# A change to a kernel

A Trainium2 kernel in raw Bass. Each change is traced through the code before it is run; then its result is given, and at the end why.

## The inputs

From the reference program:

~~~python
kernel_name = 'mk_cond_seq_d2_seqx_r8_b1f871'
~~~

The reference program's inputs, by name, type and shape:

~~~text
x: float32 [2, 512, 128]
cond_1024: float32 [2, 128]
L0_cond_norm1_w: float32 [128]
L0_cond_film1_w: float32 [128, 256]
L0_cond_film1_b: float32 [256]
L0_cond_q_w: float32 [128, 128]
L0_cond_q_b: float32 [128]
L0_cond_k_w: float32 [128, 128]
L0_cond_k_b: float32 [128]
L0_cond_v_w: float32 [128, 128]
L0_cond_v_b: float32 [128]
L0_cond_proj_w: float32 [128, 128]
L0_cond_proj_b: float32 [128]
L0_cond_norm2_w: float32 [128]
L0_cond_film2_w: float32 [128, 256]
L0_cond_film2_b: float32 [256]
L0_cond_mlp_w1: float32 [128, 512]
L0_cond_mlp_b1: float32 [512]
L0_cond_mlp_w2: float32 [512, 128]
L0_cond_mlp_b2: float32 [128]
L1_cond_W_ada: float32 [128, 128]
L1_cond_b_ada: float32 [128]
L1_cond_ln1_g: float32 [128]
L1_cond_ln1_b: float32 [128]
L1_cond_Wqkv: float32 [3072, 128]
L1_cond_qn_g: float32 [64]
L1_cond_qn_b: float32 [64]
L1_cond_kn_g: float32 [64]
L1_cond_kn_b: float32 [64]
L1_cond_Wout: float32 [128, 1024]
L1_cond_mlp_g: float32 [128]
L1_cond_mlp_b: float32 [128]
L1_cond_Wgate: float32 [8, 128]
L1_cond_fc1s: float32 [8, 512, 128]
L1_cond_b1s: float32 [8, 512]
L1_cond_fc2s: float32 [8, 128, 512]
L1_cond_b2s: float32 [8, 128]
~~~

## The kernel

This version passes the check below. Parts that the changes do not touch are left out, as marked.

~~~python
from contextlib import ExitStack
import concourse.bass as bass
from concourse import mybir
P = 128
F32 = mybir.dt.float32
F32R = mybir.dt.float32r
BF16 = mybir.dt.bfloat16
I32 = mybir.dt.int32
ALU = mybir.AluOpType
ACT = mybir.ActivationFunctionType
AX = mybir.AxisListType.X
BYTES = {F32: 4, F32R: 4, BF16: 2, I32: 4}
ROWS = {}
for _name, _n in (("cond", 2), ("norm1_w", 1), ("film1_b", 2), ("q_b", 1), ("k_b", 1), ("norm2_w", 1),
                  ("film2_b", 2), ("mlp_b1", 4), ("b_ada", 1), ("ln1_g", 1), ("ln1_b", 1), ("kq_g", 1),
                  ("kq_b", 1), ("mlp_g", 1), ("mlp_b", 1), ("b1s", 32)):
    ROWS[_name] = (sum(n for _, n in ROWS.values()), _n)
NROWS = sum(n for _, n in ROWS.values())
EARLY = ROWS["norm2_w"][0]
def wait(eng, semaphore, value):
    if isinstance(value, int) and value <= 0:
        return
    eng.wait_ge(semaphore, value)
def spread(ap, shape):
    return ap.unsqueeze(len(shape) - 1).to_broadcast(shape)
def film_attention_then_expert_choice(
# ... lines 27 to 30 left out
    B, N, D = x.shape
    TOK = B * N
    TC = TOK // P
    NC = N // P
    HD = qn_g.shape[0]
    H = Wqkv.shape[0] // 3 // HD
    WC = Wqkv.shape[0] // P
    KC = H * HD // P
    HID = mlp_w1.shape[1]
    HC = HID // P
    E, DD, _ = fc1s.shape
    CAP = TOK // E
    DC = DD // P
    UNITS = H * B
    PER = 4
    STEPS = UNITS // PER
    EPS0, EPS1 = 1e-6, 1e-5
    BITS = 30
    DIGIT = 3
    CANDS = (1 << DIGIT) - 1
    DIGITS = BITS // DIGIT
    NOWHERE = 255.0
    assert D == P and CAP == P and B == 2 and NC == 4 and HD == 64 and HC == DC == 4 and E == 8
    ctx = ExitStack()
    with ctx:
        class Area:
            def __init__(self, start):
                self.at = start
            def __call__(self, name, shape, dt=F32):
                size = BYTES[dt]
                for n in shape[1:]:
                    size *= n
                t = nc.alloc_sbuf_tensor_at(name, shape, dt, offset=self.at)
                self.at += (size + 31) // 32 * 32
                return t
        def sem(name):
            return ctx.enter_context(nc.semaphore(name))
        pair0 = ctx.enter_context(nc.psum_tensor("pair0", [P, 2, 512], F32))
        bank = [pair0[:, 0, :], pair0[:, 1, :]]
        bank += [ctx.enter_context(nc.psum_tensor(f"bank{i}", [P, 512], F32)) for i in range(2, 6)]
        pair = ctx.enter_context(nc.psum_tensor("pair", [P, 2, 512], F32))
# ... lines 72 to 107 left out
        p0 = early("p0", [P, 2, N])
        pT0 = early("pT0", [P, 2, NC, P])
        soft0 = early("soft0", [P, TC, 3])
        film1 = early("film1", [P, 2 * D])
        film2 = early("film2", [P, 2 * D])
        wq0 = early("wq0", [P, D])
        wk0 = early("wk0", [P, D])
        wv0 = early("wv0", [P, D])
        wp0 = early("wp0", [P, D])
        w10 = early("w10", [P, HID])
        w20 = early("w20", [P, HC, D])
        wada = early("wada", [P, D])
        wada_T = early("wada_T", [P, D])
        wgate = early("wgate", [E, D])
        vb0 = early("vb0", [P, D])
        pb0 = early("pb0", [P, D])
        mb0 = early("mb0", [P, D])
        wout = early("wout", [P, H * HD])
        w_all = early("w_all", [P, H, 2 * HD + D])
        wmean = early("wmean", [P, H, 2])
        experts = Area(fc_start)
        fc1_raw = experts("fc1_raw", [P, E, DC, D])
        fc2_raw = experts("fc2_raw", [P, E, DD])
        fc1_T = experts("fc1_T", [P, E, DD])
        fc2_T = experts("fc2_T", [P, E, DC, D])
        b2_all = experts("b2_all", [P, E, D])
        loop = Area(max(early.at, experts.at))
        wqkv_raw = Area(loop.at)("wqkv_raw", [P, WC, D])
        w_start = loop.at
        w_hi = loop("w_hi", [P, H, 2 * HD + D], F32R)
        w_lo = loop("w_lo", [P, H, 2 * HD + D], F32R)
        loop2_start = loop.at
        qk_sq = loop("qk_sq", [P, NC, 2, HD])
        qk_ss = loop("qk_ss", [P, NC, 2])
        qk_ms = loop("qk_ms", [P, NC, 2])
        qk_rstd = loop("qk_rstd", [P, NC, 2])
        qk_n = loop("qk_n", [P, 2, NC, 2, HD])
        v_new = loop("v_new", [P, 2, NC, D])
        v_s = loop("v_s", [P, PER, NC, D])
        kq32 = loop("kq32", [P, 2, N // 2])
        q_s = loop("q_s", [P, 2, 2, N], F32R)
        k_s = loop("k_s", [P, 2, 2, N], F32R)
        lows = loop("lows", [P, 2, 2, N], F32R)
        negmax = loop("negmax", [P, 4])
        probs = loop("probs", [P, 2, N])
        probs_T = loop("probs_T", [P, 2, NC, P])
        row_sum = loop("row_sum", [P, 2, NC])
        o_rec = loop("o_rec", [P, NC])
        moe = Area(loop2_start)
        moe2 = Area(w_start)
        onehot = moe("onehot", [P, TC, E, CAP], F32R)
        onehot_T = moe("onehot_T", [P, E, TOK], F32R)
        tn = moe2("tn", [P, TC, D])
        tn_hi = moe2("tn_hi", [P, TC, D], F32R)
        tn_lo = moe2("tn_lo", [P, TC, D], F32R)
        xa_T = moe2("xa_T", [P, TOK])
        tn_sq = moe2("tn_sq", [P, TC, D])
        y_hi = Area(area_start)("y_hi", [P, E, D], F32R)
        y_lo = Area(area_start + 4 * E * D)("y_lo", [P, E, D], F32R)
        y_sum = Area(area_start + 8 * E * D)("y_sum", [P, 2, D])
        final = Area(area_start + 12 * E * D)("final", [P, TC, D])
        sum_T = Area(area_start + 16 * E * D)("sum_T", [P, TOK])
        xg = moe("xg", [P, E, CAP])
        ug = moe("ug", [P, 2, DC, CAP])
        gate = moe("gate", [P, TC, E])
        gate_x = moe("gate_x", [P, TC, E])
        gate_m = moe("gate_m", [P, 2, TC])
        gate_r = moe("gate_r", [P, TC, E, 2], F32R)
        at_least = moe("at_least", [P, TC, CANDS, E], BF16)
        above = moe("above", [P, TC, E], BF16)
        ties = moe("ties", [P, TC, E], BF16)
        taken = moe("taken", [P, TC, E], BF16)
        rank = moe("rank", [P, TC, E])
        slot_of = moe("slot_of", [P, TC, E])
        need = moe("need", [P, E])
        thr = moe("thr", [P, E], I32)
        digit = moe("digit", [P, E], I32)
        cand = moe("cand", [P, CANDS, E], I32)
        next_offset = moe("next_offset", [P, CANDS, E], I32)
        hit = moe("hit", [P, CANDS, E])
        next_base = moe("next_base", [P, CANDS, E], I32)
        offset = moe("offset", [P, 2, CANDS, E])
        w_rows = Area(area_start + 20 * E * D)("w_rows", [E, 2, N])
        w_slot = moe("w_slot", [P, E])
        early_in, late_in, film1_in, film2_in, wada_in, x_loaded, qkv_in, bcast_in, mlp_in, wqkv_in, wout_in, fc_in = (
            sem(n) for n in ("early_in", "late_in", "film1_in", "film2_in", "wada_in", "x_loaded", "qkv_in", "bcast_in", "mlp_in",
                             "wqkv_in", "wout_in", "fc_in"))
        proj_in = sem("proj_in")
        consts = sem("consts")
        act_step, dve_step, pool_step = sem("act_step"), sem("dve_step"), sem("pool_step")
        cols_T, cols_ready, cond_exp, silu_ready, film1_done, ada_done, affine_ready = (
# ... lines 199 to 212 left out
        qkv_done, sq_done, ss_done, rstd_done, normed, v_taken, v_placed = (
            sem(n) for n in ("qkv_done", "sq_done", "ss_done", "rstd_done", "normed", "v_taken", "v_placed"))
        kqT_done, kq_affine, highs_done, lows_done, q_hi_moved, split_done, o_normed = (
            sem(n) for n in ("kqT_done", "kq_affine", "highs_done", "lows_done", "q_hi_moved", "split_done",
                             "o_normed"))
        o_rec_done = sem("o_rec_done")
# ... lines 219 to 239 left out
        def in_banks(p):
            two = pair0 if isinstance(p, int) and p == 1 else pair
            return two[:, :, :].rearrange("p a (c w) -> p (a c) w", c=2)
        def piece_at(t, p_in, lo=0, hi=P):
            half = p_in % 2 * (N // 2)
            return t[lo:hi, p_in // 2 % 2, :, half:half + N // 2]
        def group_unused(p, p_in):
            return 4 * (p - 2) if p_in % 2 == 0 else 4 * (p - 3)
        def attended(b):
            return UNITS - (B - 1 - b) * PER // B
        POOL_HEADS = H * 3 // 4
        QK_BANKS, WOUT_BANKS, V_BANKS = 2 * KC // 4, KC // 4, H // 4
        W_BANKS = QK_BANKS + WOUT_BANKS + V_BANKS
        def col(name, i=0):
            return cols[:, ROWS[name][0] + i:ROWS[name][0] + i + 1]
# ... lines 255 to 264 left out
        for name, halves in (("kq_g", (kn_g, qn_g)), ("kq_b", (kn_b, qn_b))):
            r = late_at(name)
            for half, v in enumerate(halves):
                late_loads.append((late_rows[r:r + 1, half * HD:half * HD + HD], v.rearrange("(a d) -> a d", a=1)))
        block = ctx.enter_context(nc.Block())
        @block.sync
        def _(sp):
            for dst, src in early_loads:
                sp.dma_start(dst, src).then_inc(early_in, 16)
            sp.dma_start(film1[:, :], film1_w).then_inc(film1_in, 16)
            for t, src in ((wq0, q_w), (wk0, k_w), (wv0, v_w)):
                sp.dma_start(t[:, :], src).then_inc(qkv_in, 16)
            for t, src in ((vb0, v_b), (pb0, proj_b), (mb0, mlp_b2)):
                sp.dma_start(t[:, :], src.rearrange("(a d) -> a d", a=1).to_broadcast([P, D]))\
                  .then_inc(bcast_in, 16)
            sp.dma_start(wada[:, :], W_ada).then_inc(wada_in, 16)
            for dst, src in late_loads:
                sp.dma_start(dst, src).then_inc(late_in, 16)
            sp.dma_start(film2[:, :], film2_w).then_inc(film2_in, 16)
            sp.dma_start(wp0[:, :], proj_w).then_inc(proj_in, 16)
            sp.dma_start(w10[:, :], mlp_w1).then_inc(mlp_in, 16)
            sp.dma_start(w20[:, :, :], mlp_w2.rearrange("(c p) d -> p c d", p=P)).then_inc(mlp_in, 16)
            sp.dma_start(wout[:, :], Wout).then_inc(wout_in, 16)
            sp.dma_start(wgate[:, :], Wgate).then_inc(wout_in, 16)
            sp.wait_ge(qkv_done, 1)
            sp.wait_ge(h_split, 2)
            sp.wait_ge(w_split, 3)
            sp.dma_start(fc1_raw[:, :, :, :], fc1s.rearrange("e (c p) d -> p e c d", p=P)).then_inc(fc_in, 16)
            sp.dma_start(fc2_raw[:, :, :], fc2s.rearrange("e d h -> d e h")).then_inc(fc_in, 16)
            sp.dma_start(b2_all[:, :, :], b2s.unsqueeze(0).to_broadcast([P, E, D])).then_inc(fc_in, 16)
            for half in range(2):
                sp.wait_ge(final_ready, half + 1)
                sp.dma_start(out[half].rearrange("(c p) d -> p c d", p=P),
                             final[:, half * NC:half * NC + NC, :]).then_inc(stored, 16)
            sp.wait_ge(stored, 32)
        @block.gpsimd
        def _(pool):
            steps = [0]
            def link(ins):
                steps[0] += 1
                ins.then_inc(pool_step, 1)
                pool.wait_ge(pool_step, steps[0])
            link(pool.memset(ident[:, :], 0.0))
            pool.affine_select(out=ident[:, :], in_=ident[:, :], compare_op=ALU.not_equal, fill=1.0, base=0,
                               pattern=[[-1, P]], channel_multiplier=1).then_inc(consts, 1)
            pool.memset(minus_half[:, :], -0.5).then_inc(consts, 1)
            link(pool.memset(ones_bf[:, :], 1.0))
            pool.affine_select(out=before_bf[:, :], in_=ones_bf[:, :], compare_op=ALU.is_gt, fill=0.0, base=0,
                               pattern=[[1, P]], channel_multiplier=-1).then_inc(consts, 1)
            pool.iota(iota_row[:, :], [[1, P]], base=0, channel_multiplier=0,
                      allow_small_or_imprecise_dtypes=True).then_inc(consts, 1)
            pool.wait_ge(consts, 2)
            def norm_scale(k, b, eps):
                pool.wait_ge(norm_ss, 2 * k + b + 1)
                at = slice(b * NC, b * NC + NC)
                link(pool.tensor_scalar(meansq[:, at], sumsq[:, at], 1.0 / D, eps, ALU.mult, ALU.add))
                pool.tensor_tensor(rstd[:, at], meansq[:, at], minus_half[:, at], ALU.pow).then_inc(norm_rstd, 1)
            norm_scale(0, 0, EPS0)
            norm_scale(0, 1, EPS0)
            pool.wait_ge(x_loaded, 16)
            pool.wait_ge(bcast_in, 48)
            pool.wait_ge(norm_done, 2)
            bias = lambda t: t[:, :].unsqueeze(1).to_broadcast([P, TC, D])
            pool.tensor_tensor(x_in[:, :, :], x_in[:, :, :], bias(pb0), ALU.add).then_inc(xpb_ready, 1)
            norm_scale(1, 0, EPS0)
            norm_scale(1, 1, EPS0)
            pool.wait_ge(norm_done, 4)
            pool.tensor_tensor(x_mid[:, :, :], x_mid[:, :, :], bias(mb0), ALU.add).then_inc(xmb_ready, 1)
            pool.wait_ge(w_summed, 1)
            for t in range(2):
                at = slice(t * HD, t * HD + HD)
                last = pool.tensor_tensor(w_all[:, :, at], w_all[:, :, at],
                                          spread(wmean[:, :, t], [P, H, HD]), ALU.add)
            last.then_inc(w_centred, 1)
            pool.wait_ge(w_centred, 2)
            def weights_low(lo, hi):
                pool.tensor_tensor(w_lo[:, lo:hi, :], w_all[:, lo:hi, :], w_hi[:, lo:hi, :].bitcast(F32),
                                   ALU.subtract).then_inc(w_split, 1)
            weights_low(0, POOL_HEADS // 2)
            norm_scale(2, 0, EPS1)
            weights_low(POOL_HEADS // 2, POOL_HEADS)
            norm_scale(2, 1, EPS1)
            def piece_scale(p, lows_before):
                wait(pool, ss_done, p + 1)
                wait(pool, normed, p)
                wait(pool, lows_done, lows_before)
                pool.tensor_tensor(qk_rstd[:, :, :].rearrange("p c t -> p (c t)"),
                                   qk_ms[:, :, :].rearrange("p c t -> p (c t)"),
                                   minus_half[:, 0:2 * NC], ALU.pow).then_inc(rstd_done, 1)
            def piece_low(p, p_in, scales_before):
                wait(pool, highs_done, p + 1)
                wait(pool, rstd_done, scales_before)
                wait(pool, scores_done, group_unused(p, p_in))
                pool.tensor_tensor(piece_at(lows, p_in), kq32[:, :, :], piece_at(k_s, p_in).bitcast(F32),
                                   ALU.subtract).then_inc(lows_done, 1)
            def body(i, last=False):
                for j in range(PER):
                    u = i * PER + j
                    if not (last and j >= PER - 3):
                        piece_scale(u + 3, u + 2)
                    if not (last and j >= PER - 2):
                        piece_low(u + 2, j + 2, UNITS if last else u + 4)
            piece_scale(0, 0)
            piece_scale(1, 0)
            piece_low(0, 0, 2)
            piece_low(1, 1, 2)
            piece_scale(2, 2)
            body(0)
            with pool.Fori(1, STEPS - 1) as i:
                body(i)
            body(STEPS - 1, last=True)
            for b in range(B):
                at = slice(b * NC, b * NC + NC)
                pool.wait_ge(tn_means, NC * (b + 1))
                pool.tensor_tensor(tn[:, at, :], x_att[:, at, :], spread(centre[:, at], [P, NC, D]), ALU.add)\
                    .then_inc(tn_centred, 1)
            pool.wait_ge(tn_ss, TC)
            link(pool.tensor_scalar(meansq[:, :], sumsq[:, :], 1.0 / D, EPS1, ALU.mult, ALU.add))
            link(pool.tensor_tensor(rstd[:, :], meansq[:, :], minus_half[:, :], ALU.pow))
            link(pool.tensor_tensor(tn[:, :, :], tn[:, :, :], spread(rstd[:, :], [P, TC, D]), ALU.mult))
            link(pool.tensor_copy(tn_hi[:, :, :], tn[:, :, :]))
            pool.tensor_tensor(tn_lo[:, :, :], tn[:, :, :], tn_hi[:, :, :].bitcast(F32), ALU.subtract)\
                .then_inc(tn_split, 1)
            pool.wait_ge(slots_ready, 1)
            for c in range(TC // 4 * 3, TC):
                for e in range(E):
                    last = pool.tensor_scalar(onehot[:, c, e, :], iota_row[:, :], slot_of[:, c, e:e + 1], None,
                                              ALU.is_equal)
                last.then_inc(hot_pool, 1)
        @block.scalar
        def _(act):
            act.dma_start(x_in[:, :, :], x.rearrange("b (c p) d -> p (b c) d", p=P)).then_inc(x_loaded, 16)
            act.dma_start(wqkv_raw[:, :, :], Wqkv.rearrange("(c p) d -> p c d", p=P)).then_inc(wqkv_in, 16)
            act.wait_ge(x_loaded, 16)
            def square(src, b):
                act.activation(sq0[:, b * NC:b * NC + NC, :], src[:, b * NC:b * NC + NC, :], ACT.Square)\
                   .then_inc(norm_sq, 1)
# ... lines 402 to 405 left out
            def into_h(k):
                act.wait_ge(norm_T, 2 * k + 1)
                if k < 2:
                    act.wait_ge(affine_ready, k + 1)
                act.activation(h_T[:, 0:N], bank[1][:, :], ACT.Identity, bias=affine[:, k, 1, 0:1],
                               scale=affine[:, k, 0, 0:1]).then_inc(h_act, 1)
# ... lines 412 to 416 left out
            def turned0(g):
                act.wait_ge(pT0_done, g + 1)
                wait(act, o0_done, g - 1)
                act.activation(pT0[:, g % 2, :, :].rearrange("p c n -> p (c n)"), bank[3 + g % 2][:, :],
                               ACT.Copy).then_inc(pT0_copied, 1)
# ... lines 422 to 433 left out
            def copy_weights(n):
                act.wait_ge(wT_done, n + 1)
                src = bank[5 + n % 3]
                if n < QK_BANKS:
                    t, h0 = (1, 0)[n * 4 // KC], n * 8 % H
                    act.activation(w_all[:, h0:h0 + 8, t * HD:t * HD + HD],
                                   src[:, :].rearrange("p (h d) -> p h d", d=HD), ACT.Copy)\
                       .then_inc(wT_copied, 1)
                elif n < QK_BANKS + WOUT_BANKS:
# ... lines 443 to 445 left out
                else:
                    m = n - QK_BANKS - WOUT_BANKS
                    h0 = m // 2 * 8
                    heads = w_all[:, h0:h0 + 8, 2 * HD:2 * HD + D].rearrange("p (k t) d -> p t k d", t=2)
                    act.activation(heads[:, m % 2, :, :],
                                   src[:, :].rearrange("p (h d) -> p h d", d=D), ACT.Copy)\
                       .then_inc(wT_copied, 1)
            for n in range(QK_BANKS + WOUT_BANKS):
                copy_weights(n)
            into_h(1)
            for n in range(B * HC):
                b, c = n // HC, n % HC
                act.wait_ge(u0_done, n + 1)
                act.activation(u0[:, c, b * N:b * N + N], bank[3 + n % 2][:, :], ACT.Gelu,
                               bias=col("mlp_b1", c)).then_inc(gelu0_done, 1)
                if n < V_BANKS:
                    copy_weights(QK_BANKS + WOUT_BANKS + n)
                if n == V_BANKS:
                    act.wait_ge(wT_done, W_BANKS + 1)
                    act.activation(wgate_T[:, :], bank[6][:, 0:E], ACT.Copy).then_inc(wT_copied, 1)
            act.wait_ge(norm_in, 1)
            square(xn, 0)
            act.wait_ge(consts, 2)
            act.activation(table_call[:, 0:1], minus_half[:, 0:1], ACT.Exp)
            into_h(2)
            act.wait_ge(norm_in, 2)
            square(xn, 1)
            def piece_in(p, p_in):
                wait(act, qkv_done, p + 1)
                wait(act, sq_summed, p)
                qkv = in_banks(p)
                act.activation(qk_sq[:, :, :, :].rearrange("p c t d -> p c (t d)"), qkv[:, :, 0:2 * HD],
                               ACT.Square).then_inc(sq_done, 1)
                wait(act, v_placed, p - 1)
                act.activation(v_new[:, p_in % 2, :, :], qkv[:, :, 2 * HD:2 * HD + D], ACT.Copy)\
                   .then_inc(v_taken, 1)
            def piece_place(p, p_in):
                wait(act, v_taken, p + 1)
                wait(act, pv_done, 4 * p - 8)
                heads, chunks = p_in // 2 % 2 * 2, p_in % 2 * 2
                act.activation(v_s[:, heads:heads + 2, chunks:chunks + 2, :],
                               v_new[:, p_in % 2, :, :].rearrange("p (c h) d -> p h c d", h=2), ACT.Copy)\
                   .then_inc(v_placed, 1)
            def piece_affine(p):
                wait(act, kqT_done, p + 1)
                wait(act, lows_done, p)
                act.activation(kq32[:, :, :].rearrange("p h n -> p (h n)"), bank[5][:, :], ACT.Identity,
                               bias=col("kq_b"), scale=col("kq_g")).then_inc(kq_affine, 1)
            def chunk_exp(g, u, c, j):
                wait(act, max_done, g + 1)
                if c == 0:
                    wait(act, o_rec_done, u - 1)
                wait(act, probsT_done, g - 1)
                act.activation(probs[:, c % 2, :], bank[c % 2][:, :], ACT.Exp, bias=negmax[:, c:c + 1],
                               accum_out=row_sum[:, j % 2, c:c + 1]).then_inc(exp_done, 1)
            def copy_probs(g, c):
                wait(act, probsT_done, g + 1)
                wait(act, pv_done, g - 1)
                act.activation(probs_T[:, c % 2, :, :].rearrange("p c n -> p (c n)"), bank[2 + c % 2][:, :],
                               ACT.Copy).then_inc(probs_copied, 1)
            def body(i, first=False, last=False):
                for j in range(PER):
                    u = i * PER + j
                    for c in range(NC):
                        g = u * NC + c
                        if c == 0 and not (last and j >= PER - 3):
                            piece_in(u + 3, j + 3)
                        if c == 1 and not (last and j >= PER - 2):
                            piece_affine(u + 2)
                        if not (first and j == 0 and c < 2):
                            copy_probs(g - 2, c)
                        chunk_exp(g, u, c, j)
                        if c == 3 and not (last and j >= PER - 2):
                            piece_place(u + 2, j + 2)
            piece_in(0, 0)
            piece_in(1, 1)
            piece_affine(0)
            piece_place(0, 0)
            piece_affine(1)
            piece_in(2, 2)
            piece_place(1, 1)
            body(0, first=True)
            with act.Fori(1, STEPS - 1) as i:
                body(i)
            body(STEPS - 1, last=True)
            copy_probs(UNITS * NC - 2, 0)
            copy_probs(UNITS * NC - 1, 1)
            for b in range(B):
# ... lines 534 to 548 left out
            for n in range(2 * E):
                act.wait_ge(fcT_done, n + 1)
                dst = fc1_T[:, n, :] if n < E else fc2_T[:, n - E, :, :].rearrange("p c d -> p (c d)")
                act.activation(dst, bank[1 + n % 4][:, :], ACT.Copy).then_inc(fcT_copied, 1)
            for c in range(TC):
                if c == TC - 1:
# ... lines 555 to 574 left out
        def _(dve):
            steps = [0]
            def link(ins):
                steps[0] += 1
                ins.then_inc(dve_step, 1)
                dve.wait_ge(dve_step, steps[0])
            def sum_squares(k, b):
                dve.wait_ge(norm_sq, 2 * k + b + 1)
                at = slice(b * NC, b * NC + NC)
                dve.tensor_reduce(sumsq[:, at], sq0[:, at, :], AX, ALU.add).then_inc(norm_ss, 1)
            def scaled(k, b, src):
                dve.wait_ge(norm_rstd, 2 * k + b + 1)
                at = slice(b * NC, b * NC + NC)
                dve.tensor_tensor(xn[:, at, :], src[:, at, :], spread(rstd[:, at], [P, NC, D]), ALU.mult)\
                   .then_inc(norm_done, 1)
            def into_h(k):
                dve.wait_ge(norm_T, 2 * k + 2)
                dve.tensor_scalar(h_T[:, N:TOK], bank[2][:, :], affine[:, k, 0, 1:2], affine[:, k, 1, 1:2],
                                  ALU.mult, ALU.add).then_inc(h_dve, 1)
# ... lines 594 to 602 left out
            def film_affine(k, film, fb, w):
                link(dve.tensor_scalar(affine[:, k, 0, :], film[:, 0:B], col(fb), 1.0, ALU.add, ALU.add))
                dve.tensor_scalar(affine[:, k, 0, :], affine[:, k, 0, :], col(w), None, ALU.mult)
                link(dve.tensor_scalar(affine[:, k, 1, :], film[:, B:2 * B], col(fb, 1), None, ALU.add))
# ... lines 607 to 610 left out
            def late_cols():
                dve.wait_ge(cols_T, 2)
                link(dve.tensor_copy(cols[:, EARLY:NROWS], bank[0][:, 0:NROWS - EARLY]))
                r = ROWS["kq_g"][0]
                dve.tensor_scalar(cols[HD:P, r:r + 2], cols[HD:P, r:r + 2], float(HD) ** -0.5, None, ALU.mult)
                dve.tensor_copy(wada_T[:, :], bank[0][:, P:2 * P]).then_inc(cols_ready, 1)
            def late_affine():
                dve.wait_ge(ada_done, 1)
                film_affine(1, bank[0], "film2_b", "norm2_w")
                for b in range(B):
                    dve.tensor_copy(affine[:, 2, 0, b:b + 1], col("ln1_g"))
                link(dve.tensor_scalar(affine[:, 2, 1, :], bank[0][:, 8:8 + B], col("b_ada"), col("ln1_b"),
                                       ALU.add, ALU.add))
                dve.tensor_copy(silu[:, 1, :], silu[:, 2, :]).then_inc(affine_ready, 1)
# ... lines 625 to 634 left out
            def attended0(b):
                dve.wait_ge(o0_done, NC * (b + 1))
                dve.tensor_copy(oT0[:, b * N:b * N + N], bank[5 + b][:, :]).then_inc(o0_copied, 1)
            def batch_out0(b):
                dve.wait_ge(proj0_done, b + 1)
                dve.wait_ge(xpb_ready, 1)
                dve.tensor_tensor(x_mid[:, b * NC:b * NC + NC, :], x_in[:, b * NC:b * NC + NC, :],
                                  bank[(7, 0)[b]][:, :].rearrange("p (c d) -> p c d", d=D), ALU.add)\
                   .then_inc(mid_ready, 1)
# ... lines 644 to 670 left out
            link(dve.tensor_reduce(wmean[:, :, :],
                                   w_all[:, :, 0:2 * HD].rearrange("p h (t d) -> p h t d", d=HD), AX, ALU.add, negate=True))
            dve.tensor_scalar(wmean[:, :, :], wmean[:, :, :], 1.0 / HD, None, ALU.mult).then_inc(w_summed, 1)
            dve.wait_ge(w_centred, 1)
            dve.wait_ge(wT_copied, W_BANKS)
            dve.tensor_copy(w_hi[:, :, :], w_all[:, :, :]).then_inc(w_centred, 1)
            def block_out(b):
                at = slice(b * NC, b * NC + NC)
                dve.wait_ge(y0_done, b + 1)
                dve.wait_ge(xmb_ready, 1)
                link(dve.tensor_tensor(x_att[:, at, :], x_mid[:, at, :],
                                       bank[(7, 0)[b]][:, :].rearrange("p (c d) -> p c d", d=D), ALU.add))
                link(dve.tensor_reduce(centre[:, at], x_att[:, at, :], AX, ALU.add, negate=True))
                link(dve.tensor_scalar(centre[:, at], centre[:, at], 1.0 / D, None, ALU.mult))
                dve.tensor_tensor(xn[:, at, :], x_att[:, at, :], spread(centre[:, at], [P, NC, D]), ALU.add)\
                   .then_inc(norm_in, 1)
            def split_h(b):
                at = slice(b * N, b * N + N)
                dve.wait_ge((h_act, h_dve)[b], 3)
                link(dve.tensor_copy(h_hi[:, at], h_T[:, at]))
                dve.tensor_tensor(h_lo[:, at], h_T[:, at], h_hi[:, at].bitcast(F32), ALU.subtract)\
                   .then_inc(h_split, 1)
            block_out(0)
            sum_squares(2, 0)
            rest = slice(POOL_HEADS, H)
            dve.wait_ge(w_centred, 2)
            dve.tensor_tensor(w_lo[:, rest, :], w_all[:, rest, :], w_hi[:, rest, :].bitcast(F32),
                              ALU.subtract).then_inc(w_split, 1)
            scaled(2, 0, xn)
            block_out(1)
            split_h(0)
            sum_squares(2, 1)
            def piece_ss(p):
                wait(dve, sq_done, p + 1)
                dve.tensor_reduce(qk_ss[:, :, :], qk_sq[:, :, :, :], AX, ALU.add).then_inc(sq_summed, 1)
                wait(dve, sq_summed, p + 1)
                wait(dve, rstd_done, p)
                dve.tensor_scalar(qk_ms[:, :, :], qk_ss[:, :, :], 1.0 / HD, EPS1, ALU.mult, ALU.add)\
                   .then_inc(ss_done, 1)
            def piece_norm(p, p_in):
                wait(dve, rstd_done, p + 1)
                wait(dve, v_taken, p + 1)
                wait(dve, kqT_done, p - 1)
                dve.tensor_tensor(qk_n[:, p_in % 2, :, :, :],
                                  in_banks(p)[:, :, 0:2 * HD].rearrange("p c (t d) -> p c t d", d=HD),
                                  spread(qk_rstd[:, :, :], [P, NC, 2, HD]), ALU.mult).then_inc(normed, 1)
            def piece_high(p, p_in):
                wait(dve, kq_affine, p + 1)
                wait(dve, scores_done, group_unused(p, p_in))
                dve.tensor_copy(piece_at(k_s, p_in), kq32[:, :, :]).then_inc(highs_done, 1)
                wait(dve, highs_done, p + 1)
                dve.tensor_copy(piece_at(q_s, p_in, 0, HD), piece_at(k_s, p_in, HD, P).bitcast(F32))\
                   .then_inc(q_hi_moved, 1)
            def piece_low(p, p_in):
                wait(dve, lows_done, p + 1)
                dve.tensor_copy(piece_at(q_s, p_in, HD, P), piece_at(lows, p_in, HD, P).bitcast(F32))
                wait(dve, q_hi_moved, p + 1)
                dve.tensor_copy(piece_at(k_s, p_in, HD, P), piece_at(k_s, p_in, 0, HD).bitcast(F32))\
                   .then_inc(split_done, 1)
            def chunk_max(g, s):
                wait(dve, scores_done, g + 1)
                dve.tensor_reduce(negmax[:, s:s + 1], bank[s % 2][:, :], AX, ALU.max, negate=True)\
                   .then_inc(max_done, 1)
            def unit_out(u, slot, b):
                o = bank[4][:, :].rearrange("p (c d) -> p c d", d=D)
                wait(dve, pv_done, 4 * u + 4)
                dve.reciprocal(o_rec[:, :], row_sum[:, slot, :]).then_inc(o_rec_done, 1)
                wait(dve, o_rec_done, u + 1)
                wait(dve, o_normed, u)
                for c in range(NC):
                    at = x_att[:, b * NC + c, :]
                    last = dve.scalar_tensor_tensor(out=at, in0=o[:, c, :], scalar=o_rec[:, c:c + 1], in1=at,
                                                    op0=ALU.mult, op1=ALU.add)
                last.then_inc(o_normed, 1)
            def body(i, first=False, last=False):
                for j in range(PER):
                    u = i * PER + j
                    for c in range(NC):
                        g = u * NC + c
                        if c == 3 and not (first and j == 0):
                            unit_out(u - 1, (j + 1) % 2, (j + 3) // 2 % 2)
                        chunk_max(g, c)
                        if c == 0 and not (last and j >= PER - 3):
                            piece_ss(u + 3)
                        if c == 1 and not (last and j >= PER - 2):
                            piece_high(u + 2, j + 2)
                        if c == 2 and not (last and j >= PER - 3):
                            piece_norm(u + 3, j + 3)
                        if c == 3 and not (last and j >= PER - 2):
                            piece_low(u + 2, j + 2)
            piece_ss(0)
            scaled(2, 1, xn)
            piece_norm(0, 0)
            piece_ss(1)
            into_h(2)
            split_h(1)
            piece_norm(1, 1)
            piece_high(0, 0)
# ... lines 769 to 788 left out
            link(dve.tensor_reduce(gate_m[:, 0, :], logits, AX, ALU.max))
            dve.tensor_tensor(gate_x[:, :, :], logits, spread(gate_m[:, 0, :], [P, TC, E]), ALU.subtract)\
               .then_inc(logits_sub, 1)
            dve.wait_ge(gate_exp, 1)
# ... lines 793 to 797 left out
            INITS, OPS = 1 + 2 * CANDS, 7
            def settle(n, slot):
                done = INITS + OPS * n
                dve.wait_ge(digit_step, done - 1)
                for half in range(2):
                    at = slice(half * NC, half * NC + NC)
                    dve.tensor_tensor(at_least[:, at, :, :],
                                      gate[:, at, :].unsqueeze(2).to_broadcast([P, NC, CANDS, E]),
                                      cand[:, :, :].bitcast(F32).unsqueeze(1).to_broadcast([P, NC, CANDS, E]),
                                      ALU.is_ge).then_inc(cmp_done, 1)
                dve.tensor_scalar(next_offset[:, :, :], offset[:, slot, :, :], 1.0 / (1 << DIGIT), None,
                                  ALU.mult).then_inc(digit_step, 1)
                dve.tensor_scalar(offset[:, 1 - slot, :, :], offset[:, slot, :, :], 1.0 / (1 << DIGIT), None,
                                  ALU.mult).then_inc(digit_step, 1)
                dve.wait_ge(digit_step, done + 1)
# ... lines 813 to 816 left out
                dve.scalar_tensor_tensor(out=hit[:, :, :], in0=counts, scalar=CAP - 0.5,
                                         in1=offset[:, slot, 0:1, :].to_broadcast([P, CANDS, E]),
                                         op0=ALU.is_ge, op1=ALU.mult).then_inc(digit_step, 1)
                dve.wait_ge(digit_step, done + 4)
# ... lines 821 to 828 left out
            with dve.Fori(0, DIGITS // 2) as m:
                for slot in range(2):
                    settle(2 * m + slot, slot)
            dve.wait_ge(digit_step, INITS + OPS * DIGITS)
            dve.tensor_tensor(above[:, :, :], gate[:, :, :], over(thr[:, :].bitcast(F32)), ALU.is_gt)\
# ... lines 834 to 836 left out
            link(dve.tensor_copy(gate_r[:, :, :, 0], gate[:, :, :]))
            dve.tensor_tensor(gate_r[:, :, :, 1], gate[:, :, :], gate_r[:, :, :, 0].bitcast(F32), ALU.subtract)\
               .then_inc(gate_split, 1)
            dve.wait_ge(ranks_done, 1)
# ... lines 841 to 859 left out
            def copy_weights(q):
                dve.wait_ge(w_rows_done, q + 1)
                dve.tensor_copy(w_rows[:, q, :], bank[7 - q][0:E, :]).then_inc(w_rows_copied, 1)
            def join_weights(q):
                at = 256 + E * E // 2 * q
                dve.wait_ge(wslot_done, q + 1)
                dve.tensor_reduce(w_slot[:, E // 2 * q:E // 2 * (q + 1)],
                                  bank[0][:, at:at + E // 2 * (E + 2)].rearrange("p (e k) -> p e k", k=E + 2)[:, :, 0:2],
                                  AX, ALU.add).then_inc(wslot_ready, 1)
                dve.wait_ge(wslot_ready, q + 1)
            copy_weights(0)
            for e in range(E):
# ... lines 872 to 876 left out
                dve.scalar_tensor_tensor(out=y_lo[:, e, :], in0=y_sum[:, e % 2, :], scalar=w_slot[:, e:e + 1],
                                         in1=y_hi[:, e, :].bitcast(F32), op0=ALU.mult, op1=ALU.subtract)\
                   .then_inc(y_ready, 1)
                if e == 1:
# ... lines 881 to 890 left out
        def _(pe):
            def turn4(dst, srcs):
                for n, s in enumerate(srcs):
                    last = pe.transpose(dst[:, n * P:n * P + P], s, ident[:, :])
                return last
            pe.wait_ge(consts, 1)
            pe.wait_ge(early_in, 16 * len(early_loads))
            pe.transpose(bank[0][:, 0:EARLY], early_rows[:, :], ident[0:EARLY, 0:EARLY]).then_inc(cols_T, 1)
            pe.wait_ge(cols_ready, 1)
            pe.wait_ge(film1_in, 16)
            def film_products(dst, w):
                for part in range(2):
                    last = pe.matmul(dst[:, B * part:B * part + B], w[:, part * D:part * D + D],
                                     cols[:, 0:B], start=True, stop=True)
                return last
            film_products(bank[4], film1).then_inc(film1_done, 1)
            def late_turns():
                pe.wait_ge(late_in, 16 * len(late_loads))
                pe.wait_ge(wada_in, 16)
                pe.wait_ge(v0_ready, 2)
                pe.transpose(bank[0][:, 0:NROWS - EARLY], late_rows[:, :],
                             ident[0:NROWS - EARLY, 0:NROWS - EARLY])
                pe.transpose(bank[0][:, P:2 * P], wada[:, :], ident[:, :]).then_inc(cols_T, 1)
            def late_products():
                pe.wait_ge(cols_ready, 2)
                pe.wait_ge(film2_in, 16)
                pe.wait_ge(silu_ready, 1)
                film_products(bank[0], film2)
                pe.matmul(bank[0][:, 8:8 + B], wada_T[:, :], silu[:, 2, :], start=True, stop=True)\
                  .then_inc(ada_done, 1)
            def turn_norm(k, b):
                pe.wait_ge(norm_done, 2 * k + b + 1)
                turn4(bank[1 + b], [xn[:, b * NC + c, :] for c in range(NC)]).then_inc(norm_T, 1)
# ... lines 924 to 939 left out
            def scores0(g):
                b = g // NC
                pe.wait_ge(q0_ready, b + 1)
                pe.wait_ge(k0_ready, b + 1)
                wait(pe, exp0_done, g - 1)
                pe.matmul(bank[1 + g % 2][:, :], qT0[:, g * P:g * P + P], kT0[:, b * N:b * N + N],
                          start=True, stop=True).then_inc(s0_done, 1)
            def turn0(g):
                pe.wait_ge(p0_ready, g + 1)
                if g < 2:
                    pe.wait_ge(q0_ready, 2)
                wait(pe, pT0_copied, g - 1)
                turn4(bank[3 + g % 2], [p0[:, g % 2, c * P:c * P + P] for c in range(NC)]).then_inc(pT0_done, 1)
            def mix0(g):
                b, n = g // NC, g % NC
                pe.wait_ge(pT0_copied, g + 1)
                pe.wait_ge(v0_ready, b + 1)
                for c in range(NC):
                    last = pe.matmul(bank[5 + b][:, n * P:n * P + P], v0[:, b * NC + c, :],
                                     pT0[:, g % 2, c, :], start=(c == 0), stop=(c == NC - 1))
                last.then_inc(o0_done, 1)
            def proj0(b):
                pe.wait_ge(o0_copied, b + 1)
                pe.wait_ge(proj_in, 16)
                pe.wait_ge(affine_ready, 2)
                for c in range(NC):
                    last = pe.matmul(bank[(7, 0)[b]][:, c * D:c * D + D],
                                     oT0[:, (b * NC + c) * P:(b * NC + c + 1) * P], wp0[:, :],
                                     start=True, stop=True)
                last.then_inc(proj0_done, 1)
# ... lines 970 to 987 left out
            def make_weights(n):
                wait(pe, wT_copied, n - 2)
                dst = bank[5 + n % 3]
                if n < QK_BANKS:
                    last = turn4(dst, [wqkv_raw[:, 4 * n + c, :] for c in range(4)])
                elif n < QK_BANKS + WOUT_BANKS:
                    at = (n - QK_BANKS) * 4
                    last = turn4(dst, [wout[:, (at + c) * P:(at + c + 1) * P] for c in range(4)])
                else:
                    if n == QK_BANKS + WOUT_BANKS:
                        pe.wait_ge(wT_copied, QK_BANKS + WOUT_BANKS)
                    for k in range(4):
                        m = n - QK_BANKS - WOUT_BANKS
                        h = m // 2 * 8 + 2 * k + m % 2
                        part = slice(h % 2 * HD, h % 2 * HD + HD)
                        last = pe.matmul(dst[:, k * D:k * D + D], wqkv_raw[part, 2 * KC + h // 2, :],
                                         wout_T[part, h // 2, :], start=True, stop=True)
                last.then_inc(wT_done, 1)
# ... lines 1006 to 1011 left out
            def up0(n):
                b, c = n // HC, n % HC
                if n == HC:
                    pe.wait_ge(h_dve, 2)
                wait(pe, gelu0_done, n - 1)
                pe.matmul(bank[3 + n % 2][:, :], w10[:, c * P:c * P + P], h_T[:, b * N:b * N + N],
                          start=True, stop=True).then_inc(u0_done, 1)
            def down0(b):
                pe.wait_ge(gelu0_done, HC * (b + 1))
                pe.wait_ge(wT_copied, W_BANKS)
                pe.wait_ge(mid_ready, 2)
                for c in range(NC):
                    for k in range(HC):
                        last = pe.matmul(bank[(7, 0)[b]][:, c * D:c * D + D],
                                         u0[:, k, (b * NC + c) * P:(b * NC + c + 1) * P], w20[:, k, :],
                                         start=(k == 0), stop=(k == HC - 1))
                last.then_inc(y0_done, 1)
            for n in range(HC + 2):
                up0(n)
                if 1 <= n <= V_BANKS:
                    make_weights(QK_BANKS + WOUT_BANKS + n - 1)
            pe.wait_ge(wT_copied, W_BANKS)
            pe.transpose(bank[6][:, 0:E], wgate[:, :], ident[0:E, 0:E]).then_inc(wT_done, 1)
            down0(0)
            for n in range(HC + 2, 2 * HC):
                up0(n)
            down0(1)
            turn_norm(2, 0)
            pe.wait_ge(h_split, 1)
            pe.wait_ge(w_split, 3)
            pe.wait_ge(wT_copied, W_BANKS + 1)
            def project(p, p_in, head):
                if not (isinstance(p, int) and p == 1):
                    wait(pe, normed, p)
                    wait(pe, v_taken, p)
                for c in range(2):
                    at = (p_in // 2 % 2 * NC + p_in % 2 * 2 + c) * P
                    for n, (h_part, w_part) in enumerate(((h_hi, w_hi), (h_hi, w_lo), (h_lo, w_hi))):
                        last = pe.matmul((pair0 if isinstance(p, int) and p == 1 else pair)[:, c, :], h_part[:, at:at + P],
                                         w_part[:, bass.ds(head, 2), :].rearrange("p h w -> p (h w)"),
                                         start=(n == 0), stop=(n == 2))
                last.then_inc(qkv_done, 1)
            def turn_piece(p, p_in):
                wait(pe, normed, p + 1)
                wait(pe, kq_affine, p)
                turn4(bank[5], [qk_n[:, p_in % 2, 2 * c + h, :, :].rearrange("p t d -> p (t d)")
                                for h in range(2) for c in range(2)]).then_inc(kqT_done, 1)
            def scores(g, u, c, j):
                if c == 0:
                    wait(pe, split_done, u + 2 - j % 2)
                wait(pe, exp_done, g - 1)
                at, slot, h = slice(c * P, c * P + P), j // 2, j % 2
                pe.matmul(bank[c % 2][:, :], q_s[:, slot, h, at], k_s[:, slot, h, :], start=True, stop=False)
                pe.matmul(bank[c % 2][:, :], q_s[0:HD, slot, h, at], lows[0:HD, slot, h, :],
                          start=False, stop=True).then_inc(scores_done, 1)
            def turn_probs(g, c):
                wait(pe, exp_done, g + 1)
                wait(pe, probs_copied, g - 1)
                turn4(bank[2 + c % 2], [probs[:, c % 2, k * P:k * P + P] for k in range(NC)])\
                    .then_inc(probsT_done, 1)
            def mix(g, u, c, slot):
                wait(pe, probs_copied, g + 1)
                if c == 0:
                    wait(pe, v_placed, u + 2 - slot % 2)
                    wait(pe, o_normed, u)
                for k in range(NC):
                    last = pe.matmul(bank[4][:, c * D:c * D + D], probs_T[:, c % 2, k, :],
                                     v_s[:, slot, k, :], start=(k == 0), stop=(k == NC - 1))
                last.then_inc(pv_done, 1)
            def body(i, first=False, last=False):
                for j in range(PER):
                    u = i * PER + j
                    for c in range(NC):
                        g = u * NC + c
                        scores(g, u, c, j)
                        if c == 0 and not (last and j >= PER - 2):
                            turn_piece(u + 2, j + 2)
                        if not (first and j == 0 and c < 2):
                            turn_probs(g - 2, c % 2)
                        if c == 3 and not last:
                            project(u + 4, j, 2 * i + 2)
                        if not (first and j == 0 and c < 3):
                            back = u if c == 3 else u - 1
                            mix(g - 3, back, (c + 1) % NC, j if c == 3 else (j - 1) % PER)
            project(0, 0, 0)
            project(1, 1, 0)
            turn_norm(2, 1)
            turn_piece(0, 0)
            turn_piece(1, 1)
            pe.wait_ge(h_split, 2)
            project(2, 2, 0)
            project(3, 3, 0)
            body(0, first=True)
            with pe.Fori(1, STEPS - 1) as i:
                body(i)
            body(STEPS - 1, last=True)
            G = UNITS * NC
# ... lines 1109 to 1113 left out
            def turn_tokens(b):
                pe.wait_ge(o_normed, attended(b))
                if b:
                    pe.wait_ge(xaT_act, 1)
                turn4(bank[6], [x_att[:, b * NC + c, :] for c in range(NC)]).then_inc(xaT_done, 1)
            def logits(b):
                pe.wait_ge((xaT_act, xaT_dve)[b], 1)
                for c in range(b * NC, b * NC + NC):
                    last = pe.matmul(bank[7][:, c * E:c * E + E], xa_T[:, c * P:c * P + P], wgate_T[:, :],
                                     start=True, stop=True)
                return last
# ... lines 1125 to 1129 left out
            def turn_experts(n):
                wait(pe, fcT_copied, n - 3)
                src = [fc1_raw[:, n, c, :] for c in range(4)] if n < E else \
                    [fc2_raw[:, n - E, c * P:c * P + P] for c in range(4)]
                turn4(bank[1 + n % 4], src).then_inc(fcT_done, 1)
# ... lines 1135 to 1146 left out
            def before(at, mask, done):
                flat = lambda lo, hi: bank[0][:, at + lo * E:at + hi * E]
                pe.matmul(flat(0, TC), before_bf[:, :], mask[:, :, :].rearrange("p c e -> p (c e)"),
                          start=True, stop=False, skip_group_check=True)
                for c in range(TC - 1):
                    last = pe.matmul(flat(c + 1, TC).rearrange("p (c e) -> p c e", e=E), ones_bf[:, :],
                                     mask[:, c, :].unsqueeze(1).to_broadcast([P, TC - 1 - c, E]),
                                     start=False, stop=(c == TC - 2), skip_group_check=True)
                last.then_inc(done, 1)
# ... lines 1156 to 1182 left out
            def slot_weights(q, chunks):
                for c in chunks:
                    last = pe.matmul(bank[7 - q][0:E, :],
                                     gate_r[:, c, 4 * q:4 * q + 4, :].rearrange("p e n -> p (e n)"),
                                     onehot[:, c, 4 * q:4 * q + 4, :].rearrange("p e n -> p (e n)"),
                                     start=(c == 0), stop=(c == TC - 1))
                if c == TC - 1:
                    last.then_inc(w_rows_done, 1)
            def turn_weights(q):
                pe.wait_ge(w_rows_copied, q + 1)
                for e in range(E // 2):
                    at = 256 + E * (E // 2 * q + e)
                    last = pe.transpose(bank[0][:, at:at + E], w_rows[:, q, e * CAP:e * CAP + CAP], ident[0:E, 0:E])
                last.then_inc(wslot_done, 1)
            def up(e):
                if e < 2:
                    pe.wait_ge(xg_ready, 2)
                wait(pe, gelu_done, e - 1)
                for c in range(DC):
                    last = pe.matmul(bank[1 + e % 2][:, c * CAP:c * CAP + CAP], fc1_T[:, e, c * P:c * P + P],
                                     xg[:, e, :], start=True, stop=True)
                last.then_inc(fc1_done, 1)
            def down(e):
                pe.wait_ge(gelu_done, e + 1)
                wait(pe, y_ready, e - 1)
                for c in range(DC):
                    last = pe.matmul(bank[3 + e % 2][:, 0:D], ug[:, e % 2, c, :], fc2_T[:, e, c, :],
                                     start=(c == 0), stop=(c == DC - 1))
                last.then_inc(fc2_done, 1)
            def scatter(e):
                if e == 0:
                    pe.wait_ge(hotT_copied, 2 * TC)
                pe.wait_ge(y_ready, e + 1)
                for b, dst in enumerate((bank[7], bank[5])):
                    for n, part in enumerate((y_hi, y_lo)):
                        last = pe.matmul(dst[:, :], part[:, e, :], onehot_T[:, e, b * N:b * N + N],
                                         start=(e == 0 and n == 0), stop=(e == E - 1 and n == 1))
                    if e == E - 1:
                        last.then_inc(sum_done, 1)
# ... lines 1222 to 1242 left out
_INS = ['x', 'cond_1024'] + ['L0_cond_' + n for n in (
# ... lines 1244 to 1247 left out
def kernel(**inputs):
# ... lines 1249 to 1253 left out
    for name in _INS:
        a = np.ascontiguousarray(inputs[name])
        arrays[f"in_{name}_dram"] = a
        args.append(nc.dram_tensor(f"in_{name}_dram", a.shape, mybir.dt.from_np(a.dtype),
                                   kind="ExternalInput").ap())
    args.append(nc.dram_tensor("out_dram", inputs["x"].shape, F32, kind="ExternalOutput").ap())
# ... lines 1260 to 1263 left out
~~~

## The check

Each version is built for the chip and then run in the instruction-level simulator with its race detector on. The run must end, and the outputs must be finite and agree with the reference within bounds. A version can fail by a data race, a semaphore race, a deadlock, NaN or inf, wrong values, a read of memory that it has not written, or a refusal by the build. The simulator fills memory that was never written with NaN and refuses most reads of bytes that still belong to an earlier tile.

## Change 1, to the kernel above

~~~diff
--- before.py
+++ after.py
@@ -147,7 +147,7 @@
         kq32 = loop("kq32", [P, 2, N // 2])
         q_s = loop("q_s", [P, 2, 2, N], F32R)
         k_s = loop("k_s", [P, 2, 2, N], F32R)
-        lows = loop("lows", [P, 2, 2, N], F32R)
+        k_low = loop("k_low", [P, 2, 2, N], F32R)
         negmax = loop("negmax", [P, 4])
         probs = loop("probs", [P, 2, N])
         probs_T = loop("probs_T", [P, 2, NC, P])
@@ -313,6 +313,7 @@
                                pattern=[[1, P]], channel_multiplier=-1).then_inc(consts, 1)
             pool.iota(iota_row[:, :], [[1, P]], base=0, channel_multiplier=0,
                       allow_small_or_imprecise_dtypes=True).then_inc(consts, 1)
+            link(pool.memset(k_low[HD:P, :, :, :], 0.0))
             pool.wait_ge(consts, 2)
             def norm_scale(k, b, eps):
                 pool.wait_ge(norm_ss, 2 * k + b + 1)
@@ -347,7 +348,7 @@
             def piece_scale(p, lows_before):
                 wait(pool, ss_done, p + 1)
                 wait(pool, normed, p)
-                wait(pool, lows_done, lows_before)
+                wait(pool, lows_done, 2 * lows_before)
                 pool.tensor_tensor(qk_rstd[:, :, :].rearrange("p c t -> p (c t)"),
                                    qk_ms[:, :, :].rearrange("p c t -> p (c t)"),
                                    minus_half[:, 0:2 * NC], ALU.pow).then_inc(rstd_done, 1)
@@ -355,8 +356,11 @@
                 wait(pool, highs_done, p + 1)
                 wait(pool, rstd_done, scales_before)
                 wait(pool, scores_done, group_unused(p, p_in))
-                pool.tensor_tensor(piece_at(lows, p_in), kq32[:, :, :], piece_at(k_s, p_in).bitcast(F32),
-                                   ALU.subtract).then_inc(lows_done, 1)
+                for lo, dst in ((HD, q_s), (0, k_low)):
+                    hi = lo + HD
+                    pool.tensor_tensor(piece_at(dst, p_in, lo, hi), kq32[lo:hi, :, :],
+                                       piece_at(k_s, p_in, lo, hi).bitcast(F32), ALU.subtract)\
+                        .then_inc(lows_done, 1)
             def body(i, last=False):
                 for j in range(PER):
                     u = i * PER + j
@@ -488,7 +492,7 @@
                    .then_inc(v_placed, 1)
             def piece_affine(p):
                 wait(act, kqT_done, p + 1)
-                wait(act, lows_done, p)
+                wait(act, lows_done, 2 * p)
                 act.activation(kq32[:, :, :].rearrange("p h n -> p (h n)"), bank[5][:, :], ACT.Identity,
                                bias=col("kq_b"), scale=col("kq_g")).then_inc(kq_affine, 1)
             def chunk_exp(g, u, c, j):
@@ -722,8 +726,7 @@
                 dve.tensor_copy(piece_at(q_s, p_in, 0, HD), piece_at(k_s, p_in, HD, P).bitcast(F32))\
                    .then_inc(q_hi_moved, 1)
             def piece_low(p, p_in):
-                wait(dve, lows_done, p + 1)
-                dve.tensor_copy(piece_at(q_s, p_in, HD, P), piece_at(lows, p_in, HD, P).bitcast(F32))
+                wait(dve, lows_done, 2 * p + 2)
                 wait(dve, q_hi_moved, p + 1)
                 dve.tensor_copy(piece_at(k_s, p_in, HD, P), piece_at(k_s, p_in, 0, HD).bitcast(F32))\
                    .then_inc(split_done, 1)
@@ -1062,7 +1065,7 @@
                 wait(pe, exp_done, g - 1)
                 at, slot, h = slice(c * P, c * P + P), j // 2, j % 2
                 pe.matmul(bank[c % 2][:, :], q_s[:, slot, h, at], k_s[:, slot, h, :], start=True, stop=False)
-                pe.matmul(bank[c % 2][:, :], q_s[0:HD, slot, h, at], lows[0:HD, slot, h, :],
+                pe.matmul(bank[c % 2][:, :], q_s[:, slot, h, at], k_low[:, slot, h, :],
                           start=False, stop=True).then_inc(scores_done, 1)
             def turn_probs(g, c):
                 wait(pe, exp_done, g + 1)
~~~

### Trace

1. The diff, hunk by hunk.
- SBUF name `lows` becomes `k_low`, same shape [128, 2, 2, 512] F32R, same place in `loop`.
- GpSimd gains a linked memset of `k_low[HD:P]` to 0.0, touching `pool_step`.
- `piece_scale` on GpSimd waits for `2 * lows_before` on `lows_done`.
- GpSimd's `piece_low` becomes two subtracts: partitions 64..127 into `q_s`, 0..63 into `k_low`, each incrementing `lows_done`.
- ScalarE's `piece_affine` waits for `2 * p`.
- VectorE's `piece_low` loses the copy into `q_s[HD:P]` and waits for `2 * p + 2`.
- The second score matmul uses all 128 rows of `q_s` and `k_low`.

2. Does the rename shift any address? N = 512, so `k_low` takes 2·2·512·4 = 8192 bytes per partition, as `lows` did. `negmax` and everything after it keep their offsets. No printed line outside the hunks uses `lows`, so the total is unchanged.

3. The memset runs very early, so what else holds those bytes then? `wqkv_raw` starts at `loop.at`, the start of `w_hi`. WC = 3·H·64/128 = 1.5H, hence 1.5H·512 = 768H bytes. `w_hi` alone is H·256·4 = 1024H bytes, so `wqkv_raw` ends before `w_hi` does. `k_low` lies past `w_lo`, `qk_*`, `v_new`, `v_s`, `kq32`, `q_s` and `k_s`. The `early` and `experts` areas end at or before `loop.at`. The memset hits nothing live. Lines 72 to 107 are left out, but `loop` starts at the maximum of both areas as they stand.

4. Do later writers destroy the zeros before the last score? During attention only `piece_low` writes `k_low`, through `piece_at(dst, p_in, lo, hi)` with lo = 0, hi = 64. The overlays in `moe` start at `loop2_start` and cover the same range as before. They are filled by the expert phase after attention; for example, slots depend on gate logits, which need `o_normed` at `attended(b)`. Zeros on partitions 64..127 therefore last through every unit.

5. Is the memset legal and ordered? It is a GpSimd write to SBUF, 64 partitions from 64, free size 2048, destination dtype F32R. The Trainium skill lists `memset` among the common GPSIMD operations and places no F32R limit on it; whether a builder check objects is not shown. Zero needs no rounding. Ordering: `link` increments `pool_step` and waits for the third step (ident, ones_bf, k_low), and the counter is local to this queue in the printed code. GpSimd later increments `lows_done`, VectorE waits on it and increments `split_done`, and TensorE waits on that before the first `scores`. The chain reaches the readers.

6. Arithmetic, rows first. `kq32` holds k on 0..63 and q on 64..127. `piece_high` puts rounded k and q into `k_s`, then moves q_hi to `q_s[0:64]`. The new pass lo = 64 writes `kq32[64:128] - k_s[64:128]` = q_low into `q_s[64:128]`. The pass lo = 0 writes k − k_hi into `k_low[0:64]`. The final VectorE copy gives `k_s[64:128]` = k_hi. First matmul: q_hi·k_hi + q_low·k_hi. Second: q_hi·k_low + q_low·0. That equals the old sum, with finite q_low. The old route rounded to F32R in `lows` and copied it; the direct write rounds once to the same value.

7. Shapes and partitions: `piece_at` gives [64, 2, 256] and `kq32[lo:hi]` gives [64, 2, 256]. Inputs and output start together at 64 or at 0, so each Q7 core stays in its own partitions. The matmul has K = 128 on both operands, M = 128, N = 512, output one 2 KiB bank; both operands remain F32R.

8. Could GpSimd overwrite `q_s[64:128]` while TensorE still reads it? It waits `scores_done` for `group_unused(p, p_in)`. Piece 4: 4·2 = 8, so units 0 and 1, the users of slot 0, are finished. Piece 5: 4·(5−3) = 8, the same units. Piece 6: 16, units 2 and 3 finished for slot 1. The last piece, UNITS−1, waits 4·(UNITS−4), the end of unit UNITS−5, and its slot was last used by units UNITS−6 and UNITS−5. The widened second matmul is itself the one that increments `scores_done`, so its reads are covered too.

9. GpSimd and VectorE now both write `q_s` at the same time. VectorE's move covers partitions 0..63 and GpSimd's subtract covers 64..127, so the bytes are disjoint. Reads of `k_s[64:128]` by both are reads only. VectorE's overwrite of `k_s[64:128]` follows `lows_done` ≥ 2p+2 and `q_hi_moved` ≥ p+1. Both GpSimd reads and the VectorE move are finished. The removed copy had no wait of its own except the one kept in new form.

10. Counts by hand. Piece 0 brings `lows_done` to 2, piece 1 to 4. `piece_scale(2, 2)` waits 4: met. VectorE piece 0 waits 2, piece 1 waits 4. ScalarE `piece_affine(1)` waits 2, so `kq32` is free only after both subtracts of piece 0. In a middle trip at u = 8, `piece_scale(11, 10)` waits 20; pieces 0..9 are already issued, giving 20. Last trip: `piece_scale(UNITS-1, UNITS-2)` waits 2·UNITS−4, with pieces through UNITS−3 issued. The final VectorE wait is 2·UNITS, met exactly. An odd value never satisfies a wait early, since every target is even and a piece's two increments come from one queue.

11. Does a new wait cycle arise? Piece p+1's subtract waits `highs_done` p+2, which needs `kq_affine` p+2, which needs `lows_done` 2(p+1), already produced by piece p. The dependency shape matches the former one with doubled numbers. `2 * lows_before` on a loop expression resembles `4 * p - 8` already used in a wait.

12. Visibility for TensorE: `split_done` comes from a VectorE instruction issued after the wait on both subtracts, and `scores` waits `u + 2 - j % 2`: 2 for u = 0 and 2 for u = 1, so both halves of the pair are present, including `q_s[64:128]`.

13. Weighing: the riskiest new access is the full-height read of `q_s` and `k_low` by the second matmul. It is closed by `wait(dve, lows_done, 2 * p + 2)` ahead of `split_done`, and by the linked memset for the zero rows. The remaining doubt is a builder objection to an F32R memset. The forecast is that the version passes.

Verdict before the run: it passes the check (chance of passing: 86 in 100).

### Result

The version was refused by the build.

~~~text
AssertionError: memset: ap has dtype dt.float32r, which MEMSET cannot write (the compiler back end fails NEFF generation with NCC_IXCG864, an ISA check); memset a float32 bitcast of the access pattern instead, ap.bitcast(dt.float32), which fills it with the constant's float32 bits (a float32r matmul truncates the low 12 mantissa bits of whatever the tile holds)
  line 1263, in kernel: film_attention_then_expert_choice(nc, *args)
  line 300, in film_attention_then_expert_choice: @block.gpsimd
  line 316, in _: link(pool.memset(k_low[HD:P, :, :, :], 0.0))
~~~

## Trying a fix

Steps 5 and 13 left this open as a possible builder objection to an F32R memset. The message settles it: line 316, `link(pool.memset(k_low[HD:P, :, :, :], 0.0))`, names a dt.float32r destination, which MEMSET cannot write. The repair must fill the same bytes through a float32 view; the bits of 0.0 need no rounding.

~~~diff
--- before.py
+++ after.py
@@ -314,5 +314,5 @@
             pool.iota(iota_row[:, :], [[1, P]], base=0, channel_multiplier=0,
                       allow_small_or_imprecise_dtypes=True).then_inc(consts, 1)
-            link(pool.memset(k_low[HD:P, :, :, :], 0.0))
+            link(pool.memset(k_low[HD:P, :, :, :].bitcast(F32), 0.0))
             pool.wait_ge(consts, 2)
             def norm_scale(k, b, eps):
~~~

The float32 view is what the message asks for, and the kernel already uses `.bitcast(F32)` on slices of `k_s`. Element size, address and the linked order stay the same, and zero survives any truncation by a float32r matmul. The remaining risk is a check that wants float32r operands written by a rounding producer, or a race in the doubled `lows_done` counts that the refusal hid; the counts were recounted in step 10 and hold. Chance of passing: 85 in 100.

The patched version failed with a data race.

~~~text
RaceCondition: Serialization hazard (Pool instruction with Q7 core 4 writing SBUF partitions 64-79 then Pool instruction with Q7 core 0 writing SBUF partitions 64-79): the earlier instruction is Pool instruction #11 and engine Pool is only synchronized with Pool instructions through #9 when the current instruction issues; two Q7 cores both reading, or both writing, the same 16 SBUF partitions at the same time can corrupt data and hang the Pool engine (seen on trn2 hardware). Make the Pool engine wait for the earlier instruction's completion before it issues the current one.
Earlier instruction:
I-214 :  PL Iota out=[dt.float32@iota_row_52_set:[[128, 128], [1, 128]]] pattern=[[1, 128]] base=0 channel_multiplier=0  update:S[consts]++1
Current instruction:
I-215 :  PL Memset out=[dt.float32@k_low_117_set+131072:[[2048, 64], [1, 2048]]] mode=Const constant=0  update:S[pool_step]++1
~~~

### A second try, on top of the first

The first fault is gone: the build accepts the float32 memset, and a hazard it hid now shows. Pool cores are counted from an operand's start partition. I-214, the iota of `iota_row`, starts at 0, so core 4 writes partitions 64-79. I-215, the memset of `k_low[HD:P]`, starts at 64, so core 0 writes them. No wait orders the two: Pool is synchronized through #9, the iota is #11. The added memset sets it off; step 7 overlooked the shift. A repair here can use one start partition, or put a wait or an explicit drain between the two. Filling all of `k_low` gives core 4 the same partitions, and `piece_low` later rewrites 0..63. The same shift recurs around the `lo = 64` subtract: `rstd_done` guards its entry and `lows_done` each later `piece_scale`. After the last piece no direct wait precedes the full-height work on `tn`, so one is added.

~~~diff
--- before.py
+++ after.py
@@ -314,5 +314,5 @@
             pool.iota(iota_row[:, :], [[1, P]], base=0, channel_multiplier=0,
                       allow_small_or_imprecise_dtypes=True).then_inc(consts, 1)
-            link(pool.memset(k_low[HD:P, :, :, :].bitcast(F32), 0.0))
+            link(pool.memset(k_low[:, :, :, :].bitcast(F32), 0.0))
             pool.wait_ge(consts, 2)
             def norm_scale(k, b, eps):
@@ -378,4 +378,5 @@
                 body(i)
             body(STEPS - 1, last=True)
+            pool.wait_ge(lows_done, 2 * UNITS)
             for b in range(B):
                 at = slice(b * NC, b * NC + NC)
~~~

The iota and the memset now share a start partition, and `link` completes the memset before later work. Entering a piece, `rstd_done` covers the preceding scale; leaving it, `2 * lows_before` covers both subtracts; two pieces in a row shift no core onto partitions of another. The new wait expects 2·UNITS, exactly the total, so it cannot stall. Remaining risks are the bounds comparison and a hazard in left-out lines. Chance of passing: 87 in 100.

The patched version passed the check.

The run confirms that the float32 view and the full-height fill cure both faults for the check; the patched version was not run on a chip. It gives up the half-height fill: rows 0..63 are zeroed too, though `piece_low` rewrites them. `pool.wait_ge(lows_done, 2 * UNITS)` was not tested alone and may be more order than needed, since what increments `tn_means` stands in left-out lines. No further printed place needs mending.

## Why change 1 failed

Two rules decide the case. MEMSET cannot write a float32r access pattern, whatever the constant; this comes from the build's message. Before the change, `lows` was written only by a subtract, and no printed memset had a destination declared F32R.

The refusal hid a second fault. The Trainium skill's page on the GPSIMD engine says that consecutive Pool instructions are not a barrier between Q7 cores: a core starts its share of the next instruction while others may still be busy with the last. In a compute instruction the cores are counted from the operand's start partition. A half-height operand starting at 64 therefore gives the upper rows to other cores than a full-height one does, and where both are read, or both are written, a wait or an explicit drain has to stand between the two.

Before the change, the printed Pool work around this place ran full height, so each core kept its rows. The fill of all of `k_low` restores that here. `link` did not help in the change: it waits after the memset, not before it.

On a chip. The build refuses this version, so no program exists and nothing reaches a chip.

The trace in hindsight. Step 5 is where the first fault was missed. It had the right operand, "destination dtype F32R", and then closed with "places no F32R limit on it" and "Zero needs no rounding". Rounding was never the question; the question was which dtypes the instruction can write. Step 13 kept the objection as a remaining doubt but still forecast a pass. The printed F32R writes are copies and arithmetic, so none of them vouches for memset.

Step 7 is where the second fault was missed. It says that each Q7 core stays "in its own partitions", which holds inside one subtract but not from one instruction to the next. Step 5 checked the order from the memset to its readers and did not ask what Pool still had in flight ahead of it. The same question put to the two subtracts has a good answer in the waits on `rstd_done` and `lows_done`.

The counts in steps 3, 8 and 10 hold on recount.

To carry over. When a change adds a memset, check the declared dtype of its destination as well as the value: a float32r access pattern is refused even for 0.0, and a float32 bitcast is the way to fill it. When it adds a Pool instruction with another start partition than its neighbours, work out which Q7 core each of them puts on each 16 partitions, because the cores are counted from that start. The two subtracts of a piece, at 64 and then at 0, share no partitions and need none between them.
